# A change to a kernel

A Trainium2 kernel in Tile for eight cores. Each change is traced through the code before it is run; then its result is given, and at the end why.

## The inputs

From the reference program:

~~~python
kernel_name = 'mk_adj_resnorm_d2_adj_r2_b72ab8'
_drawn_inputs = setup_float32
def setup_float32(seed: int=0):
    np.random.seed(seed)
    _w = jnp.asarray
    def _rec_inputs():
        import jax
        import jax.numpy as jnp
        _gk = jax.random.key(0)
        x = -0.0002928 + 1 * jax.random.normal(jax.random.fold_in(_gk, 1), (128, 128, 256), jnp.float32)
        _a = jax.random.bernoulli(jax.random.fold_in(_gk, 2), 0.0625, (128, 128, 128))
        _a = jnp.logical_or(_a, jnp.swapaxes(_a, -1, -2))
        _a = jnp.logical_or(_a, jnp.eye(128, dtype=bool))
        _af = _a.astype(jnp.float32)
        _af = _af * jax.random.uniform(jax.random.fold_in(_gk, 3), (128, 128, 128), jnp.float32, 0.05, 1)
        adj = _af
        return (x, adj)
    x, adj = _rec_inputs()
    def _L0_gnn_setup():
        import jax, jax.numpy as jnp
        import numpy as np
        B, N, DIN, DOUT, K = (4, 1024, 256, 256, 3)
        key = jax.random.key(0)
        ks = jax.random.split(key, 8)
        X = jax.random.normal(ks[0], (B, N, DIN), dtype=jnp.float32)
        A = jax.random.uniform(ks[1], (B, N, N), dtype=jnp.float32)
        Wv = jax.random.normal(ks[2], (DIN, DOUT), dtype=jnp.float32) * 0.02
        bv = jax.random.normal(ks[3], (DOUT,), dtype=jnp.float32) * 0.02
        aw = jax.random.normal(ks[4], (2 * DOUT, 1), dtype=jnp.float32) * 0.05
        ab = jax.random.normal(ks[5], (1,), dtype=jnp.float32) * 0.05
        Wk = jax.random.normal(ks[6], (K, DIN, DOUT), dtype=jnp.float32) * 0.02
        bk = jax.random.normal(ks[7], (K, DOUT), dtype=jnp.float32) * 0.02
        return {'X': X, 'A': A, 'Wv': Wv, 'bv': bv, 'aw': aw, 'ab': ab, 'Wk': Wk, 'bk': bk}
    _L0_gnn_all = _L0_gnn_setup()
    _L0_gnn_in = {k: v for k, v in _L0_gnn_all.items() if k in ('Wv', 'bv', 'aw', 'ab', 'Wk', 'bk')}
    del _L0_gnn_all
    def _L1_gnn_setup():
        import jax, jax.numpy as jnp
        import numpy as np
        EPS = 1e-06
        key = jax.random.key(0)
        k1, k2, k3 = jax.random.split(key, 3)
        B, N, F, O = (8, 2048, 256, 256)
        x = jax.random.normal(k1, (B, N, F), dtype=jnp.float32)
        adj = jax.random.uniform(k2, (B, N, N), dtype=jnp.float32)
        W = jax.random.normal(k3, (O, 2 * F), dtype=jnp.float32) * (1.0 / np.sqrt(2 * F))
        return {'x': x, 'adj': adj, 'W': W}
    _L1_gnn_all = _L1_gnn_setup()
    _L1_gnn_in = {k: v for k, v in _L1_gnn_all.items() if k in ('W',)}
    del _L1_gnn_all
    return {'x': x, 'adj': adj, 'L0_gnn_Wv': _L0_gnn_in['Wv'], 'L0_gnn_bv': _L0_gnn_in['bv'], 'L0_gnn_aw': _L0_gnn_in['aw'], 'L0_gnn_ab': _L0_gnn_in['ab'], 'L0_gnn_Wk': _L0_gnn_in['Wk'], 'L0_gnn_bk': _L0_gnn_in['bk'], 'L1_gnn_W': _L1_gnn_in['W']}
def setup_float32(seed=0):
    import zlib
    import numpy as np
    out = dict(_drawn_inputs(seed))
    spreads = {}
    factors = {'L0_gnn_Wv': 4.412, 'L0_gnn_bv': 23.531, 'L0_gnn_aw': 4.499}
    for name, (base, spread) in spreads.items():
        noise = np.random.default_rng([zlib.crc32(name.encode()), seed]).standard_normal(out[name].shape)
        drawn = base * np.exp(spread * noise) if base else spread * noise
        out[name] = jnp.asarray(drawn.astype(out[name].dtype))
    for name, factor in factors.items():
        out[name] = (out[name] * factor).astype(out[name].dtype)
    return out
def setup_inputs():
    return {k: jnp.asarray(v).astype(jnp.bfloat16) for k, v in setup_float32(0).items()}
~~~

## The kernel

This version passes the check below.

~~~python
import concourse.bass as bass
from concourse import mybir
from concourse.libnrt import (
    PhysicalAddress,
    get_dma_mask_from_physical,
    logical_to_physical_core_id,
)
AF = mybir.ActivationFunctionType
OP = mybir.AluOpType
BF = mybir.dt.bfloat16
FP = mybir.dt.float32
ENG = mybir.EngineType
NB = 16
NP = NB // 2
NG = NB // 4
D = 256
N = 128
EPS_HI = 0x8D / 2.0**47
ORDER = """
w.0 w.1 w.2 w.3 w.4 w.5 w.6 w.7 w.8 w.9 w.10 w.11 w.12 xp.0 vt w.13 xc.0 vc w.14 v xp.1 vb tz.0.2 dg.0 te.0.2
qa.0 dd.0 p2.0 da.1 da.0 bb ha.0 bc tm.0.2 tz.4.4 xc.1 p2c.0 tz.8.4 te.4.4 ta.0.2 p2.2 te.8.4 tm.4.4 p2.4 ta.4.4
ts.0.2 p2.3 tl.0.2 p2c.2 xb.2 tm.8.4 ts.4.4 ti.0.2 qa.2 p2c.3 tl.4.4 tn.0.2 p2c.4 ti.4.4 xb.0 qb.0 tn.4.4 qa.3
qc.0 dg.1 ta.8.4 xb.3 qb.3 dd.1 hb.0 qc.3 qb.2 r.0 ts.8.4 xb.4 ha.3 qc.2 tl.8.4 ra.0 hb.3 ti.8.4 xb.5 rs.0
tz.12.4 r.3 rr.0 ha.2 tn.8.4 te.12.4 ra.3 p2.5 yd.0 y0.0 hb.2 y1.0 da.2 a0.0 p2c.5 rs.3 qa.4 ac0.0 r.2 qb.4 rr.3
a1.0 tm.12.4 ha.4 qc.4 ra.2 ta.12.4 o0.0 ac1.0 yd.3 rs.2 hb.4 o1.0 y1.3 rr.2 y0.3 a1.3 r.4 z.0 ts.12.4 a0.3 yd.2
tz.2.2 ra.4 za.0 ac0.3 y1.2 qa.5 ac1.3 zs.0 o0.3 te.2.2 y0.2 o1.3 ze.0 rs.4 zr.0 a1.2 tl.12.4 n1.0 qb.5 rr.4
n0.0 p2.7 z.3 qc.5 a0.2 yd.4 zs.3 ha.5 ac0.2 sd.0 hb.5 y0.4 p2c.7 da.3 ti.12.4 ze.3 r.5 o0.2 ac1.2 a0.4 y1.4
zr.3 ra.5 o1.2 tn.12.4 ac0.4 qa.7 n1.3 z.2 n0.3 qb.7 tm.2.2 sd.3 a1.4 rs.5 qc.7 ha.7 ta.2.2 za.2 rr.5 hb.7 zs.2
ac1.4 o0.4 r.7 yd.5 ze.2 o1.4 y0.5 zr.2 y1.5 a0.5 ra.7 n1.2 a1.5 n0.2 ac0.5 ts.2.2 p2.6 rs.7 ac1.5 o0.5 z.4 rr.7
sd.2 o1.5 p2c.6 tl.2.2 zs.4 ti.2.2 qa.6 z.5 yd.7 ze.4 y0.7 qb.6 zr.4 yb.7 za.5 ha.6 qc.6 n1.4 n0.4 zs.5 a0.7
hb.6 tn.2.2 ac0.7 p2.1 ze.5 sd.4 r.6 zr.5 qa.1 p2c.1 n1.5 rs.6 o0.7 y1.7 qb.1 n0.5 rr.6 ha.1 z0.7 qc.1 sd.5 yd.6
zs0.7 a1.7 y0.6 hb.1 y1.6 ac1.7 zg0.7 r.1 a1.6 a0.6 ac1.6 o1.7 ze0.7 rs.1 zr0.7 ac0.6 z1.7 rr.1 o0.6 nb0.7 zs1.7
n0.7 yd.1 o1.6 zg1.7 yb.1 y0.1 sd0.7 y1.1 ze1.7 z0.6 a0.1 zr1.7 a1.1 zs0.6 ac0.1 n1.7 zg0.6 ac1.1 z1.6 sd1.7
o0.1 ze0.6 zs1.6 zr0.6 o1.1 zg1.6 n0.6 ze1.6 z.1 sd0.6 zr1.6 nb1.6 zs.1 n1.6 sd1.6 ze.1 zr.1 n0.1 n1.1 sd.1
""".split()
ALPHA_ON_DVE = {0, 4, 8}
SPLIT = {6, 7}
RES_ON_POOL = {0, 2, 4, 5}
Z_BY_ACT = {0, 2, 5}
R_BY_ACT = {7}
BIAS_BY_MAX = {0, 2, 3, 4, 5}
XB_ON_DVE = set()
RA_ON_DVE = {0, 2, 7}
ZA_ON_DVE = {0, 2, 5}
P2_ON_DVE = {0}
Q_ON_DVE = set()
AD_ON_DVE = {1}
RR_BY_ACT = set()
ZR_BY_ACT = {14}
XT_ON_DVE = {1}
N_ON_ACT = {13, 14}
Y_ON_ACT = {1, 7}
BC_ON_ACT = True
YA_ON_DVE = set()
def input_shard_spec():
    b = ("core_a", "core_b", "hbm")
    return {"x": (b, None, None), "adj": (b, None, None)}
def kernel(tc, ins, outs):
    nc = tc.nc
    x, adj, out = ins["x"], ins["adj"], outs[0]
    Wv, bv, aw, ab = ins["L0_gnn_Wv"], ins["L0_gnn_bv"], ins["L0_gnn_aw"], ins["L0_gnn_ab"]
    Wk, bk, W1 = ins["L0_gnn_Wk"], ins["L0_gnn_bk"], ins["L1_gnn_W"]
    with (
        tc.sbuf_pool(name="const", bufs=1) as cp,
        tc.sbuf_pool(name="work", bufs=6) as wp,
        tc.psum_pool(name="pt", bufs=2) as pt,
        tc.psum_pool(name="pm", bufs=6) as pm,
    ):
        chunks = [c for p in range(NP) for c in ([(p, 0, 1), (p, 1, 1)] if p in SPLIT else [(p, 0, 2)])]
        stage = {c: cp.tile([N, 8, c[2], D], BF, name=f"stage{c[0]}{c[1]}") for c in chunks}
        res = {c: cp.tile([N, c[2], D], BF, name=f"res{c[0]}{c[1]}") for c in chunks}
        xT = cp.tile([N, 2, NB * N], BF, name="xT")
        xn = cp.tile([N, NB, D], BF, name="xn")
        ajT = cp.tile([N, NB, N], BF, name="ajT")
        adT = cp.tile([N, NB + 1, N], BF, name="adT")
        wk = cp.tile([N, 3, 2, D], BF, name="wk")
        wvT = cp.tile([N, 2, D], BF, name="wvT")
        w1T = cp.tile([N, 4, D], BF, name="w1T")
        bks = cp.tile([N, D], BF, name="bks")
        rows = cp.tile([6, N], BF, name="rows")
        abb = cp.tile([N, 1], BF, name="abb")
        ones = cp.tile([N, N], BF, name="ones")
        tT = cp.tile([N, NB, N], BF, name="tT")
        eps5 = cp.tile([N, 1], FP, name="eps5")
        eps12 = cp.tile([1, 2, N], BF, name="eps12")
        mhalf = cp.tile([N, 2], FP, name="mhalf")
        xflat = x.rearrange("b n d -> (b n) d")
        aflat = adj.rearrange("b i j -> (b i) j")
        xr = x.rearrange("b n d -> n b d")
        nc.vector.memset(ones[:], 1.0)
        nc.vector.memset(bks[:], 0.0)
        nc.vector.memset(eps5[:], 1e-5)
        nc.vector.memset(eps12[:, 0, :], EPS_HI)
        nc.vector.memset(eps12[:, 1, :], 1e-12 - EPS_HI)
        nc.vector.memset(mhalf[:], -0.5)
        def ld_xT(q, b0, nb):
            rs = slice(b0 * N, (b0 + nb) * N)
            q.dma_start_transpose(out=xT[:, :, rs], in_=xflat[rs, :])
        def ld_aT(b0, nb):
            nc.sync.dma_start_transpose(out=ajT[:, b0:b0 + nb, :], in_=aflat[b0 * N:(b0 + nb) * N, :])
        nc.scalar.dma_start(out=xn[:, 0:2, :], in_=xr[:, 0:2, :])
        nc.sync.dma_start_transpose(out=wvT[:], in_=Wv[:, :])
        nc.gpsimd.dma_start(out=rows[0:4, :], in_=aw.rearrange("(k o) u -> k (o u)", k=4))
        nc.gpsimd.dma_start(out=rows[4:6, :], in_=bv.rearrange("(k o) -> k o", k=2))
        nc.scalar.dma_start(out=xn[:, 2:4, :], in_=xr[:, 2:4, :])
        wkr = Wk.rearrange("k (c p) o -> p k c o", p=N)
        nc.scalar.preload_act_table_set("natural_log_exp_and_others")
        nc.scalar.dma_start(out=wk[:, 1:3, :, :], in_=wkr[:, 1:3, :, :])
        nc.scalar.dma_start(out=wk[:, 0:1, :, :], in_=wkr[:, 0:1, :, :])
        nc.gpsimd.dma_start(out=abb[:], in_=ab[:].partition_broadcast(N))
        nc.gpsimd.dma_start(out=bks[0:3, :], in_=bk[:, :])
        ld_aT(0, 8)
        ld_xT(nc.sync, 4, 4)
        ld_xT(nc.sync, 8, 4)
        ld_xT(nc.sync, 12, 4)
        ld_aT(8, 8)
        nc.sync.dma_start(out=xn[:, 4:8, :], in_=xr[:, 4:8, :])
        nc.sync.dma_start_transpose(out=w1T[:], in_=W1[:, :])
        nc.sync.dma_start(out=xn[:, 8:16, :], in_=xr[:, 8:16, :])
        idt = adT[:, 0, :]
        nc.gpsimd.affine_select(
            out=idt, in_=ones[:], pattern=[[-1, N]], compare_op=OP.is_equal, fill=0.0, base=0, channel_multiplier=1
        )
        cols = cp.tile([N, 6], BF, name="cols")
        vb = cp.tile([N, 4], BF, name="vb")
        bsum = cp.tile([N, D], BF, name="bsum")
        nbsum = cp.tile([N, D], BF, name="nbsum")
        cst = cp.tile([N, 1], FP, name="cst")
        cst2 = cp.tile([N, 1], FP, name="cst2")
        deg = cp.tile([N, NB], FP, name="deg")
        rdeg = cp.tile([N, NB, 1], FP, name="rdeg")
        epsd = cp.tile([N, NB], FP, name="epsd")
        T = {}
        def f_w(k):
            if k == 0:
                T["w"] = pm.tile([N, D], FP, name="wps", tag="pm")
            nc.tensor.matmul(T["w"][:], lhsT=ones[:], rhs=ones[:, 0:1].broadcast_to([N, D]), start=True, stop=True)
        def f_xp(k):
            T["xp", k] = pm.tile([N, 2, 2 * N], BF, name="xps", tag="pm")
            for c in range(2):
                for u in range(2):
                    nc.tensor.transpose(
                        T["xp", k][:, c, u * N:(u + 1) * N], xn[:, 2 * k + u, c * N:(c + 1) * N], idt
                    )
        def f_xc(k):
            dst = xT[:, :, 2 * k * N:(2 * k + 2) * N]
            (nc.vector.tensor_copy if k in XT_ON_DVE else nc.scalar.copy)(dst, T["xp", k][:])
        def f_vt():
            T["rows"] = pt.tile([N, 6], BF, name="rowps", tag="pt")
            nc.tensor.transpose(T["rows"][:], rows[:], idt[0:6, 0:6])
        def f_vc():
            nc.vector.tensor_copy(cols[:], T["rows"][:])
        def f_v():
            T["v"] = pt.tile([N, 5], FP, name="vps", tag="pt")
            for k in range(2):
                for c in range(2):
                    for h in range(2):
                        nc.tensor.matmul(
                            T["v"][:, 2 * k + c:2 * k + c + 1], lhsT=wvT[:, h, c * N:(c + 1) * N],
                            rhs=cols[:, 2 * k + h:2 * k + h + 1], start=(h == 0), stop=(h == 1),
                        )
            for i in range(4):
                nc.tensor.matmul(
                    T["v"][:, 4:5], lhsT=cols[:, 4 + i % 2:5 + i % 2].broadcast_to([N, N]), rhs=cols[:, i:i + 1],
                    start=(i == 0), stop=(i == 3),
                )
        def f_vb():
            nc.vector.tensor_copy(vb[:], T["v"][:, 0:4])
            nc.vector.tensor_tensor(out=cst[:], in0=T["v"][:, 4:5], in1=abb[:], op=OP.add)
            nc.vector.tensor_scalar(out=cst2[:], in0=cst[:], scalar1=0.2, scalar2=None, op0=OP.mult)
        def vrep(k, c):
            return vb[:, 2 * k + c:2 * k + c + 1].broadcast_to([N, N])
        def f_tz(b0, nb):
            z = T["z", b0] = pt.tile([N, nb, N], FP, name="zps", tag="pt")
            for c in range(2):
                nc.tensor.matmul(z[:], lhsT=vrep(1, c), rhs=xT[:, c, b0 * N:(b0 + nb) * N], start=(c == 0), stop=False)
            for b in range(nb):
                for c in range(2):
                    nc.tensor.matmul(z[:, b, :], lhsT=xT[:, c, (b0 + b) * N:(b0 + b + 1) * N], rhs=vrep(0, c),
                                     start=False, stop=(b == nb - 1 and c == 1))
        def f_te(b0, nb):
            T["e2", b0] = wp.tile([N, nb, N], BF, name="e2")
            nc.scalar.activation(T["e2", b0][:], T["z", b0][:], AF.Exp, bias=cst2[:], scale=0.2)
            T["e1", b0] = wp.tile([N, nb, N], BF, name="e1")
            nc.scalar.activation(T["e1", b0][:], T["z", b0][:], AF.Exp, bias=cst[:])
        def f_tm(b0, nb):
            T["e", b0] = wp.tile([N, nb, N], BF, name="e")
            nc.vector.tensor_tensor(out=T["e", b0][:], in0=T["e1", b0][:], in1=T["e2", b0][:], op=OP.max)
        def f_ta(b0, nb):
            T["al", b0] = wp.tile([N, nb, N], BF, name="al")
            eng = nc.vector if b0 in ALPHA_ON_DVE else nc.gpsimd
            eng.tensor_tensor(out=T["al", b0][:], in0=T["e", b0][:], in1=ajT[:, b0:b0 + nb, :], op=OP.mult)
        def f_ts(b0, nb):
            T["rs", b0] = pt.tile([N, nb], FP, name="sps", tag="pt")
            rs = T["rs", b0]
            for k in range(2):
                nc.tensor.matmul(rs[:], lhsT=eps12[:, k, :], rhs=ones[0:1, 0:nb], start=(k == 0), stop=False)
            for b in range(nb):
                nc.tensor.matmul(
                    rs[:, b:b + 1], lhsT=T["al", b0][:, b, :], rhs=ones[:, 0:1], start=False, stop=(b == nb - 1)
                )
        def f_tl(b0, nb):
            T["rc", b0] = wp.tile([N, nb], BF, name="rc")
            with nc.allow_low_precision("the transition matrix is kept in bf16"):
                nc.vector.reciprocal(out=T["rc", b0][:], in_=T["rs", b0][:])
        def f_ti(b0, nb):
            T["ri", b0] = pt.tile([N, nb, N], FP, name="rps", tag="pt")
            for b in range(nb):
                nc.tensor.matmul(
                    T["ri", b0][:, b, :], lhsT=T["rc", b0][:, b:b + 1].broadcast_to([N, N]), rhs=idt,
                    start=True, stop=True,
                )
        def f_tn(b0, nb):
            nc.vector.tensor_tensor(out=tT[:, b0:b0 + nb, :], in0=T["al", b0][:], in1=T["ri", b0][:], op=OP.mult)
        def f_dg(h):
            T["d", h] = pt.tile([N, NB // 2], FP, name="dps", tag="pt")
            for b in range(NB // 2):
                nc.tensor.matmul(
                    T["d", h][:, b:b + 1], lhsT=ajT[:, NB // 2 * h + b, :], rhs=ones[:, 0:1], start=True, stop=True
                )
        def f_dd(h):
            hs = slice(NB // 2 * h, NB // 2 * (h + 1))
            nc.vector.tensor_scalar(out=deg[:, hs], in0=T["d", h][:], scalar1=1e-6, scalar2=None, op0=OP.max)
            nc.vector.reciprocal(out=rdeg[:, hs, 0], in_=deg[:, hs])
            nc.vector.scalar_tensor_tensor(
                out=epsd[:, hs], in0=deg[:, hs], scalar=1e-5, in1=deg[:, hs], op0=OP.mult, op1=OP.mult
            )
        def f_da(g):
            gs = slice(4 * g, 4 * g + 4)
            (nc.vector if g in AD_ON_DVE else nc.gpsimd).tensor_tensor(
                out=adT[:, 4 * g + 1:4 * g + 5, :], in0=ajT[:, gs, :],
                in1=rdeg[:, gs, :].broadcast_to([N, 4, N]), op=OP.mult,
            )
        def f_bb():
            T["bb"] = pt.tile([N, D], FP, name="bps", tag="pt")
            nc.tensor.matmul(T["bb"][:], lhsT=ones[:], rhs=bks[:], start=True, stop=True)
        def f_bc():
            if BC_ON_ACT:
                nc.scalar.copy(bsum[:], T["bb"][:])
                nc.scalar.activation(nbsum[:], T["bb"][:], AF.Copy, scale=-1.0)
                return
            nc.vector.tensor_copy(bsum[:], T["bb"][:])
            nc.vector.tensor_scalar(out=nbsum[:], in0=bsum[:], scalar1=-1.0, scalar2=None, op0=OP.mult)
        def f_xb(p):
            t = T["xb", p] = wp.tile([N, 2, D], BF, name="xb", bufs=8)
            eng = nc.vector if p in XB_ON_DVE else nc.gpsimd
            eng.tensor_tensor(out=t[:], in0=xn[:, 2 * p:2 * p + 2, :], in1=bsum[:, None, :].broadcast_to([N, 2, D]), op=OP.add)
        def xw(ps, p, k, started):
            for u in range(2):
                b = 2 * p + u
                for c in range(2):
                    nc.tensor.matmul(ps[:, u, :], lhsT=xT[:, c, b * N:(b + 1) * N], rhs=wk[:, k, c, :],
                                     start=not started, stop=False)
                    started = True
        def tx(ps, p, src):
            for u in range(2):
                nc.tensor.matmul(ps[:, u, :], lhsT=tT[:, 2 * p + u, :], rhs=src[:, u, :], start=False, stop=(u == 1))
        def f_p2(p):
            ps = T["p2", p] = pm.tile([N, 2, D], FP, name="p2ps", tag="pm")
            for u in range(2):
                b = 2 * p + u
                for c in range(2):
                    nc.tensor.matmul(ps[:, u, :], lhsT=xT[:, c, b * N:(b + 1) * N], rhs=wk[:, 2, c, :],
                                     start=(c == 0), stop=(c == 1))
        def f_p2c(p):
            t = wp.tile([N, 2, D], BF, name="p2", bufs=8)
            (nc.vector.tensor_copy if p in P2_ON_DVE else nc.scalar.copy)(t[:], T["p2", p][:])
            T["p2", p] = t
        def f_qa(p):
            T["q", p] = pm.tile([N, 2, D], FP, name="qps", tag="pm")
            xw(T["q", p], p, 1, False)
        def f_qb(p):
            tx(T["q", p], p, T["p2", p])
        def f_qc(p):
            t = wp.tile([N, 2, D], BF, name="q")
            (nc.vector.tensor_copy if p in Q_ON_DVE else nc.scalar.copy)(t[:], T["q", p][:])
            T["q", p] = t
        def f_ha(p):
            T["h", p] = pm.tile([N, 2, D], FP, name="hps", tag="pm")
            by_max = p in BIAS_BY_MAX
            if not by_max:
                nc.tensor.matmul(
                    T["h", p][:], lhsT=ones[:], rhs=bks[:, None, :].broadcast_to([N, 2, D]), start=True, stop=False
                )
            xw(T["h", p], p, 0, not by_max)
        def f_hb(p):
            tx(T["h", p], p, T["q", p])
        def relu_add(key, src, other, n, pool):
            t = T[key] = wp.tile([N, n, D], BF, name=key[0])
            if pool:
                T["relu", key] = wp.tile([N, n, D], BF, name="relu")
                nc.scalar.activation(T["relu", key][:], src, AF.Relu)
            else:
                nc.vector.scalar_tensor_tensor(out=t[:], in0=src, scalar=0.0, in1=other, op0=OP.max, op1=OP.add)
        def f_r(p):
            if p in BIAS_BY_MAX:
                T["r", p] = wp.tile([N, 2, D], BF, name="r")
                T["relu", ("r", p)] = wp.tile([N, 2, D], BF, name="relu")
                nc.vector.tensor_tensor(
                    out=T["relu", ("r", p)][:], in0=T["h", p][:], in1=nbsum[:, None, :].broadcast_to([N, 2, D]), op=OP.max
                )
            else:
                relu_add(("r", p), T["h", p][:], xn[:, 2 * p:2 * p + 2, :], 2, p in R_BY_ACT)
        def f_ra(p):
            eng = nc.vector if p in RA_ON_DVE else nc.gpsimd
            other = T["xb", p][:] if p in BIAS_BY_MAX else xn[:, 2 * p:2 * p + 2, :]
            eng.tensor_tensor(out=T["r", p][:], in0=T["relu", ("r", p)][:], in1=other, op=OP.add)
        def stats(src, n):
            st = wp.tile([N, 2, 3], FP, name="st")
            nc.vector.bn_stats(
                out=st[:].rearrange("p u s -> p (u s)"), in_=src.rearrange("p u d -> p d u") if n == 2 else src[:, 0, :]
            )
            return st
        def apply(eng, dst, src, m, rstd, u):
            eng.tensor_scalar(
                out=dst[:, u, :], in0=src[:, u, :], scalar1=m[:, u, 1:2], scalar2=rstd[:, u:u + 1],
                op0=OP.subtract, op1=OP.mult,
            )
        def shift(m, rstd, n):
            t = wp.tile([N, n], FP, name="shift")
            nc.vector.scalar_tensor_tensor(
                out=t[:], in0=m[:, 0:n, 1], scalar=-1.0, in1=rstd[:, 0:n], op0=OP.mult, op1=OP.mult
            )
            return t
        def apply_act(dst, src, sh, rstd, u):
            nc.scalar.activation(dst[:, u, :], src[:, u, :], AF.Identity, bias=sh[:, u:u + 1], scale=rstd[:, u:u + 1])
        def f_rs(p):
            m = T["rm", p] = stats(T["r", p][:], 2)
            if p in RR_BY_ACT:
                T["rr", p] = wp.tile([N, 2], FP, name="rr")
                nc.vector.tensor_scalar(
                    out=T["rr", p][:], in0=m[:, :, 2], scalar1=1.0 / D, scalar2=1e-5, op0=OP.mult, op1=OP.add
                )
        def f_rr(p):
            if p in RR_BY_ACT:
                nc.gpsimd.tensor_tensor(out=T["rr", p][:], in0=T["rr", p][:], in1=mhalf[:], op=OP.pow)
                return
            t = T["rr", p] = wp.tile([N, 2], FP, name="rr")
            nc.scalar.activation(t[:], T["rm", p][:, :, 2], AF.Ln, bias=eps5[:], scale=1.0 / D)
            nc.scalar.activation(t[:], t[:], AF.Exp, scale=-0.5)
        def f_yd(p):
            t = T["rr", p]
            nc.vector.tensor_tensor(out=t[:], in0=t[:], in1=deg[:, 2 * p:2 * p + 2], op=OP.mult)
            T["y", p] = wp.tile([N, 2, D], BF, name="y")
        def f_y0(p):
            apply(nc.vector, T["y", p], T["r", p], T["rm", p], T["rr", p], 0)
        def f_yb(p):
            T["yb", p] = shift(T["rm", p], T["rr", p], 2)
        def f_y1(p):
            if p in Y_ON_ACT:
                apply_act(T["y", p], T["r", p], T["yb", p], T["rr", p], 1)
                return
            apply(nc.vector, T["y", p], T["r", p], T["rm", p], T["rr", p], 1)
        def f_a(u, p):
            b = 2 * p + u
            ps = T["a", p, u] = pm.tile([N, 2, 2, N], FP, name="yps", tag="pm")
            for c in range(2):
                nc.tensor.matmul(ps[:, c, :, :], lhsT=T["y", p][:, u, c * N:(c + 1) * N],
                                 rhs=adT[:, 0:b + 2:b + 1, :], start=True, stop=True)
        def f_ac(u, p):
            t = wp.tile([N, 2, 2, N], BF, name="ya", bufs=8)
            (nc.vector.tensor_copy if 2 * p + u in YA_ON_DVE else nc.scalar.copy)(t[:], T["a", p, u][:])
            T["a", p, u] = t
        def f_o(u, p):
            if p in SPLIT:
                ps = T["o", p, u] = pm.tile([N, 1, D], FP, name="ops", tag="pm")
                dst = ps[:, 0, :]
            else:
                if u == 0:
                    T["o", p] = pm.tile([N, 2, D], FP, name="ops", tag="pm")
                dst = T["o", p][:, u, :]
            for i in range(4):
                nc.tensor.matmul(dst, lhsT=T["a", p, u][:, i % 2, i // 2, :], rhs=w1T[:, i, :],
                                 start=(i == 0), stop=(i == 3))
        def f_z(u, p):
            key, n, u0 = ("z", p, u), (2 if u is None else 1), (u or 0)
            src = T["o", p] if u is None else T["o", p, u]
            relu_add(key, src[:], T["y", p][:, u0:u0 + n, :], n, p in Z_BY_ACT)
        def f_za(u, p):
            key = ("z", p, u)
            (nc.vector if p in ZA_ON_DVE else nc.gpsimd).tensor_tensor(out=T[key][:], in0=T["relu", key][:], in1=T["y", p][:], op=OP.add)
        def f_zs(u, p):
            T["zm", p, u] = stats(T["z", p, u][:], 2 if u is None else 1)
        def f_zg(u, p):
            st = T["zm", p, u]
            m = T["zm", p, u] = wp.tile([N, 1, 3], FP, name="mv")
            nc.vector.bn_aggr(out=m[:, 0, 1:3], in_=st[:].rearrange("p u s -> p (u s)"))
        def f_ze(u, p):
            n, b = (2 if u is None else 1), 2 * p + (u or 0)
            T["zr", p, u] = wp.tile([N, n], FP, name="zr")
            nc.vector.scalar_tensor_tensor(
                out=T["zr", p, u][:], in0=T["zm", p, u][:, 0:n, 2], scalar=1.0 / D if n == 2 else 1.0,
                in1=epsd[:, b:b + n], op0=OP.mult, op1=OP.add,
            )
        def f_zr(u, p):
            t = T["zr", p, u]
            if 2 * p + (u or 0) in ZR_BY_ACT:
                nc.gpsimd.tensor_tensor(out=t[:], in0=t[:], in1=mhalf[:, 0:(2 if u is None else 1)], op=OP.pow)
                return
            nc.scalar.activation(t[:], t[:], AF.Ln)
            nc.scalar.activation(t[:], t[:], AF.Exp, scale=-0.5)
        def f_nb(u, p):
            T["nb", p, u] = shift(T["zm", p, u], T["zr", p, u], 2 if u is None else 1)
        def f_n(u, p):
            key, c, i = ((p, u), (p, u, 1), 0) if p in SPLIT else ((p, None), (p, 0, 2), u)
            if 2 * p + u in N_ON_ACT:
                apply_act(res[c], T[("z", *key)], T[("nb", *key)], T[("zr", *key)], i)
                return
            eng = nc.gpsimd if u == 1 and p in RES_ON_POOL else nc.vector
            apply(eng, res[c], T[("z", *key)], T[("zm", *key)], T[("zr", *key)], i)
        ov = out.rearrange("(r b) n d -> n r b d", r=8)
        sent = []
        def f_sd(u, p):
            c = (p, u or 0, 2 if u is None else 1)
            b, n, sem = 2 * p + c[1], c[2], cc.sems[len(sent)]
            for arm in tc.SwitchCoreId([ENG.Pool, ENG.SP], n=256):
                rank = arm.logical % 8
                if rank == 0:
                    if not sent:
                        cc.wait_entry_barrier(synchronizes=[res[c][:]])
                    cc.wait_inc(sem, 3 * 16 + 4 * 8, acquire=[stage[c][:]])
                    nc.sync.dma_start(out=ov[:, 0, b:b + n, :], in_=res[c][:])
                    for i in range(n):
                        nc.sync.dma_start(out=ov[:, 1:8, b + i, :], in_=stage[c][:, 1:8, i, :])
                else:
                    dst = PhysicalAddress.from_phys(
                        logical_to_physical_core_id(arm.logical - rank, arm.node_id_4, trn_type="TRN2")
                    )
                    mask = get_dma_mask_from_physical(arm.pa.phys, dst.phys)
                    cc.remote_dma(
                        stage[c][:, rank, :, :].rearrange("p b d -> p (b d)"),
                        res[c][:].rearrange("p b d -> p (b d)"),
                        remote_sem=sem, pid=dst.pnc, routing_id=dst.rid, dma_engine_mask=mask,
                    )
            sent.append(c)
        pieces = {k[2:]: f for k, f in locals().items() if k.startswith("f_")}
        def emit(piece):
            name, *args = piece.split(".")
            args = [int(a) for a in args]
            base = name.rstrip("01")
            if base in ("a", "ac", "o", "n") or (base in ("z", "zs", "zg", "ze", "zr", "nb", "sd") and base != name):
                args = [int(name[-1])] + args
                name = base
            elif name in ("z", "za", "zs", "ze", "zr", "nb", "sd"):
                args = [None] + args
            pieces[name](*args)
        first_send = next(i for i, piece in enumerate(ORDER) if piece.startswith("sd"))
        opened = max(i for i, piece in enumerate(ORDER[:first_send]) if piece.startswith("da.")) + 1
        with tc.manual_schedule(engines={ENG.PE, ENG.Activation, ENG.DVE, ENG.Pool}):
            for piece in ORDER[:opened]:
                emit(piece)
            with tc.collective(
                replica_groups=[list(range(8))], shared_outs=[stage[c][:] for c in chunks], sems=len(chunks)
            ) as cc:
                for piece in ORDER[opened:]:
                    emit(piece)
~~~

## The check

Each version is built for the chip and then run in the instruction-level simulator with its race detector on. The run must end, and the outputs must be finite and agree with the reference within bounds. A version can fail by a data race, a semaphore race, a deadlock, NaN or inf, wrong values, a read of memory that it has not written, or a refusal by the build. The simulator fills memory that was never written with NaN and refuses most reads of bytes that still belong to an earlier tile. Tile gives a tile its slot at its first write; tiles of one tag take their slots in the order in which the code first writes them, while other ready work may be reordered; a deadlock over slots is found when the kernel is built.

## Change 1, to the kernel above

~~~diff
--- before.py
+++ after.py
@@ -431,7 +431,12 @@
                         stage[c][:, rank, :, :].rearrange("p b d -> p (b d)"),
                         res[c][:].rearrange("p b d -> p (b d)"),
                         remote_sem=sem, pid=dst.pnc, routing_id=dst.rid, dma_engine_mask=mask,
+                        local_sem=cc.sems[-1],
                     )
+                    if len(sent) == len(chunks) - 1:
+                        cc.wait_inc(
+                            cc.sems[-1], len(chunks) * bin(mask).count("1"), acquire_for_writing=[res[k][:] for k in chunks], block_collective=True
+                        )
             sent.append(c)
         pieces = {k[2:]: f for k, f in locals().items() if k.startswith("f_")}
         def emit(piece):
@@ -450,7 +455,7 @@
             for piece in ORDER[:opened]:
                 emit(piece)
             with tc.collective(
-                replica_groups=[list(range(8))], shared_outs=[stage[c][:] for c in chunks], sems=len(chunks)
+                replica_groups=[list(range(8))], shared_outs=[stage[c][:] for c in chunks], sems=len(chunks) + 1
             ) as cc:
                 for piece in ORDER[opened:]:
                     emit(piece)
~~~

### Trace

1. The hunks in order.
 - Hunk 1a: each `cc.remote_dma` gains `local_sem=cc.sems[-1]`, so the sender's completions count on a local semaphore.
 - Hunk 1b: in the sender arm, when `len(sent) == len(chunks) - 1`, one `cc.wait_inc` is added on `cc.sems[-1]`. Its count is `len(chunks) * bin(mask).count("1")`, with `acquire_for_writing` over all `res` tiles and `block_collective=True`.
 - Hunk 2: `sems=len(chunks)` becomes `len(chunks) + 1`. No tile, tag, bank or shape changes.

2. Semaphore indices. `NP` is 8 and `SPLIT` is {6, 7}, so `chunks` holds 6 whole pairs plus 4 halves, which is 10. The collective now has 11 semaphores. `cc.sems[len(sent)]` runs over 0 for `sd.0`, 5 for `sd0.7` and 9 for `sd.1`; `cc.sems[-1]` is index 10. Does the new semaphore share a count with an arrival semaphore? It cannot, since index 10 is never reached by `len(sent)`. With `sems=10` it would have been index 9; hunk 2 prevents that.

3. Does the guard fire exactly once per sender? The `sd` pieces in `ORDER` are `sd.0 sd.3 sd.2 sd.4 sd.5 sd0.7 sd1.7 sd0.6 sd1.6 sd.1`, ten in all. `sent.append(c)` stands after the arm loop, so all arms of one piece see the same length: 0 at `sd.0`, 4 at `sd.5`, 9 at `sd.1`. The guard is true only at `sd.1`, the last piece, in each nonzero-rank arm.

4. Can the wait starve? Each nonzero rank issues ten remote DMAs, the tenth being issued just above the wait in the same arm. The mask depends on `arm` and `dst` only, so one core uses the same mask for all ten. The receiver's passing count `3 * 16 + 4 * 8` = 80 describes seven senders, three with 16 engines and four with 8. With `local_sem` counting one per participating engine, a 16-engine sender reaches 160 and waits for 160; an 8-engine sender reaches 80 and waits for 80. The Trainium skill's DMA page says that each participating engine posts one increment after its data on the hardware path, but that the software path posts from all 16 whatever the shape. Would a masked remote DMA then add 16 locally? The receiver count shows that an 8-engine mask yields 8 at the far end; the printed lines do not state the local count separately. Starvation would need fewer than one per masked engine, which nothing here suggests.

5. Can different increments meet the wait? A wait for a partial total would be unsafe, because the DMA page warns that increments of several DMAs in flight on one semaphore mix. Here ten DMAs do share index 10, but the only wait is for the sum of all ten. With 8 per DMA, nine complete transfers give 72 and the wait needs 80; with 16 they give 144 against 160. No proper subset of the increments reaches the threshold.

6. Rank 0 never increments index 10 and never waits on it; only sender arms do both. `local_sem` belongs to the sending core, so senders do not add to one another's counter. The receiver's arrival wait of 80 per chunk is untouched, because `remote_sem=sem` remains.

7. Does `acquire_for_writing` create a cycle? It touches ten `res` tiles. Their writers, the `n` pieces, all precede their `sd`; `n0.1` and `n1.1` stand directly before `sd.1`. Readers are the earlier remote DMAs and, in rank 0 arms, the `nc.sync` stores. No later piece writes `res`, and `sd.1` ends `ORDER`, so blocking Pool or SP there holds up no computation needed for the sends. Rank 0's progress needs the arrivals, and those are issued before the wait. The edge points backward only.

8. Legality of the new operands: `cc.sems[-1]` is an allocated semaphore of the same collective, and `mask` is in scope in the `else` arm, where it is assigned before use. `bin(mask)` needs an integer; the helper's return type is not printed. One extra semaphore is little against the 256 on the core, of which some are reserved. `block_collective` has no printed definition; the Trainium skill does not say.

9. Forecast: no certain fault follows from the printed lines. The riskiest access is the sender's release of `res` while ten DMAs may still be reading it. It is closed by `len(chunks) * bin(mask).count("1")`, the complete total on a semaphore of its own. The residual risk is a local increment that differs from the mask's bit count. A pass is expected.

Verdict before the run: it passes the check (chance of passing: 75 in 100).

### Result

The version passed the check.

## Why change 1 passed

A near version deadlocked:

~~~text
concourse.bass_interp.DeadlockException: Deadlock detected!
 Core 2 deadlocked waiting for Sem97 (barrier_Pool_Activation_PE_DVE_SP_release), sem=0 is_ge 1 in instruction I-18956
 Core 2 deadlocked waiting for Sem110 (collective_9_88), sem=0 is_ge 80 in instruction I-25543
~~~

From that version to this one:

~~~diff
--- before.py
+++ after.py
@@ -411,5 +411,4 @@
         ov = out.rearrange("(r b) n d -> n r b d", r=8)
         sent = []
-        counts = {}
         def f_sd(u, p):
             c = (p, u or 0, 2 if u is None else 1)
@@ -429,5 +428,4 @@
                     )
                     mask = get_dma_mask_from_physical(arm.pa.phys, dst.phys)
-                    counts[rank] = counts.get(rank, 0) + bin(mask).count("1")
                     cc.remote_dma(
                         stage[c][:, rank, :, :].rearrange("p b d -> p (b d)"),
@@ -438,5 +436,5 @@
                     if len(sent) == len(chunks) - 1:
                         cc.wait_inc(
-                            cc.sems[-1], counts[rank], acquire_for_writing=[res[k][:] for k in chunks], block_collective=True
+                            cc.sems[-1], len(chunks) * bin(mask).count("1"), acquire_for_writing=[res[k][:] for k in chunks], block_collective=True
                         )
             sent.append(c)
~~~

The place most likely to break is the total in the sender's wait. `len(chunks) * bin(mask).count("1")` is taken inside the arm, from that arm's `mask`. Ten sends on `cc.sems[-1]` give 80 with an 8-engine mask or 160 with a 16-engine one, which is what that core's own DMAs post at one per masked engine. With `block_collective=True` this is a real Pool wait, so its number must be reachable.

The near version used `counts[rank]`, a dictionary filled while the program is being built. `tc.SwitchCoreId(..., n=256)` builds arms for many logical cores, and `rank = arm.logical % 8` folds them onto eight ranks. If all 256 arms are built, 32 arms share a key, and at `sd.1` the first arm of a rank already asks for 9 × 32 + 1 = 289 mask counts where its core posts 10. Pool would never pass.

The message shows core 2 at a barrier release and at Sem110, `sem=0 is_ge 80`; it does not print the Pool wait. Likely core 2 is a sender: the 80 is rank 0's `3 * 16 + 4 * 8`, which the join pads onto other arms and the end of the kernel waits for, and the blocked Pool never reached that padding.

The deciding rule, that a count on a `local_sem` must cover only increments its own core executes, comes from the code; the joining rule is a settled fact of the tools.

On a chip. No chip run of this version is shown, and a pass in the simulator leaves that open.

The trace in hindsight. The forecast was right. Step 4 decided it: mask fixed per core, ten sends, totals 160 and 80; step 5's 72 against 80 and 144 against 160 recount correctly. Step 7's "blocking Pool or SP there" left the engine open: with `block_collective=True` the wait runs on Pool. Step 6 is false in "Rank 0 never increments index 10 and never waits on it": the join pads rank 0's count up to the largest total of the sender arms, and the end of the kernel waits for every announced count; step 5's "the only wait" misses that wait too. The pass settles, for the simulator, step 8's doubt about `bin(mask)`, and shows that the local count is not less than one per masked engine. Step 8 left `block_collective` undefined, and step 7 rested on that unprinted behaviour. The trace did not consider a total gathered over several arms, which is what the near version got wrong.

To carry over. When a wait on a `local_sem` inside a per-core arm takes its total from Python code, check that the number counts only the increments that this one core executes, since code that builds the arms runs for every arm, and a blocking wait on too large a total never ends.
